# A change to a kernel

A Trainium2 kernel in raw Bass. Each change is traced through the code before it is run; then its result is given, and at the end why.

## The inputs

From the reference program:

~~~python
kernel_name = 'mk_gps_d1_gnn_r8_3ffd64'
~~~

The reference program's inputs, by name, type and shape:

~~~text
x: float32 [6250, 256]
src: int32 [106250]
dst: int32 [106250]
edge_weight: float32 [106250]
L0_gnn_weight: float32 [256, 256]
L0_mix_Wqkv: float32 [1536, 256]
L0_mix_Wout: float32 [256, 512]
L0_mix_bout: float32 [256]
L0_ffn_gate_w: float32 [256, 16]
L0_ffn_gate_b: float32 [16]
L0_ffn_w1: float32 [16, 256, 512]
L0_ffn_b1: float32 [16, 512]
L0_ffn_w2: float32 [16, 512, 256]
L0_ffn_b2: float32 [16, 256]
L0_ffn_gamma: float32 [256]
L0_ffn_beta: float32 [256]
~~~

## The kernel

This version passes the check below. Parts that the changes do not touch are left out, as marked.

~~~python
from contextlib import ExitStack
import concourse.bass as bass
from concourse import mybir
F32 = mybir.dt.float32
I32 = mybir.dt.int32
U32 = mybir.dt.uint32
ALU = mybir.AluOpType
ACT = mybir.ActivationFunctionType
AX = mybir.AxisListType
P = 128
N = 6250
D = 256
KD = D // P
CH = 7
NC = 7
NT = NC * CH
# ... lines 17 to 23 left out
GT = 3
WIN = 4
W = P // WIN
BT = GT * WIN
TILES = -(-EDGES // P)
NB = -(-TILES // BT)
NG = NB * WIN
ET = NB * BT
GW = 448
NW = NP // GW
ACT_ROWS = 5
E, F = 16, 512
FC = F // P
TS = 128
# ... lines 38 to 44 stand in the diff
NPOS = [(2 * n + E * (TS - 1)) // TS for n in ROWS_OF]
SURE = [-(-2 * n // TS) for n in ROWS_OF]
POS0 = [sum(NPOS[:p]) for p in range(NPART + 1)]
NPOSITIONS = POS0[NPART]
PART = [max(p for p in range(NPART) if PT[p] <= q) for q in range(NT)]
# ... lines 50 to 61 stand in the diff
def complete(q):
# ... lines 63 to 98 stand in the diff
        if not tiles or ready[tiles[0][0]] > b:
# ... lines 100 to 152 stand in the diff
GATES_BEFORE = [sum(b - a for o, (a, b) in enumerate(GROUPS) if _AT["gate", o] < _AT["mix", g]) for g in range(len(GROUPS))]
MIXES_BEFORE = [sum(b - a for o, (a, b) in enumerate(GROUPS) if _AT["mix", o] < _AT["gate", g]) for g in range(len(GROUPS))]
FIN_AT = {q: n for n, q in enumerate(q for f in FINS for q in range(*FIN[f]))}
assert MIXES == GATES == list(range(len(GROUPS)))
assert [w[1:] for w in ORDER if w[0] == "moe"] == [(p, j) for p in range(NPART) for j in range(NPOS[p])]
assert sorted(FIN_AT) == list(range(NT)) and FINS == [w[1] for w in ORDER if w[0] == "fin2"]
assert [w[1] for s in POOL_AFTER for w in s if w[0] == "pick"] == FINS
assert [w[1] for s in POOL_AFTER for w in s if w[0] == "scatter"] == list(range(NPART))
TURNS = [("kv", q) for q in range(NT)]
for _w in ORDER:
    if _w[0] in ("mix", "gate"):
        TURNS += [(_w[0], q) for q in range(*GROUPS[_w[1]])]
    if _w[0] == "rank":
# ... lines 166 to 172 stand in the diff
    return sum(g % 2 == s for g in range(POS0[p + 1]))
def rows_loaded(s, p):
    return sum(g % XB == s for g in range(POS0[p + 1]))
def gps_layer(nc, x, src, dst, first_dst, edge_w, gnn_w, wkv, wq, wout, bout, gate_w, gate_b,
# ... lines 177 to 179 left out
    ys = [nc.dram_tensor(f"results_by_slot{i}", (NPOS[i] * TS + (2 * P if i == NPART - 1 else 0), D), F32, kind="Internal").ap() for i in range(NPART)]
    with ExitStack() as ctx:
        def sb(name, shape, dt=F32):
            return ctx.enter_context(nc.sbuf_tensor(name, shape, dt))
        def sem(name):
            return ctx.enter_context(nc.semaphore(name))
        def sems(name, n):
            return [sem(f"{name}{i}") for i in range(n)]
        X2 = sb("X2", [P, NT, D])
        aggT = sb("aggT", [P, KD, NP])
# ... lines 190 to 196 stand in the diff
        KV_ROOM = KD * 2 * INNER + 2 * NJ * D + NJ * P + 3 * 2 * INNER
        MOE_ROOM = WB * (W1ROW + W2BROW) + 2 * (FC * TS + KD * TS) + XB * D
        room = sb("room", [P, max(KV_ROOM, MOE_ROOM)])
        def carve(space):
            at = [0]
            def take(*shape):
# ... lines 203 to 205 left out
                at[0] += n
                assert at[0] <= space.shape[1]
                piece = space[:, at[0] - n:at[0]]
# ... lines 209 to 217 left out
        ks = [take(INNER) for _ in range(2)]
        vs = [take(INNER) for _ in range(2)]
        take = carve(room[:, :])
        w1_sb = [take(W1ROW) for _ in range(WB)]
        w2_sb = [take(W2BROW) for _ in range(WB)]
        hT = [take(FC, TS) for _ in range(2)]
        xg = [take(D) for _ in range(XB)]
        xgT = [take(KD, TS) for _ in range(2)]
        R = E * MOST
        desk = sb("desk", [P, 6 * R + 2 * D + max(NPOS) * E])
        take = carve(desk[:, :])
# ... lines 229 to 234 stand in the diff
        relp = sb("relp", [P, NB])
        base_i = sb("base_i", [P, NB], I32)
        ident = sb("ident", [P, P])
        iota = sb("iota", [P, P])
# ... lines 239 to 241 left out
        bout_b = sb("bout_b", [P, D])
        gamma_b = sb("gamma_b", [P, D])
        beta_b = sb("beta_b", [P, D])
        gb_b = sb("gb_b", [P, E])
        logits = sb("logits", [P, MG, E])
        top8 = sb("top8", [P, MG, 8])
        top8_i = sb("top8_i", [P, MG, 8], U32)
        top = sb("top", [P, 2, NT])
# ... lines 250 to 255 stand in the diff
        f_r = sb("f_r", [P, FG])
        kv_var = [sb(f"kv_var{i}", [P, 2 * HEADS]) for i in range(2)]
        kv_r = sb("kv_r", [P, 2 * HEADS])
        kv_s = sb("kv_s", [P, HEADS])
        eps_t = sb("eps_t", [P, 1])
        slot_f = sb("slot_f", [P, 2, NT])
# ... lines 262 to 276 stand in the diff
        base_w = flat[:, NG:2 * NG]
        lowest = flat[:, 2 * NG:2 * NG + NB]
        base_b = flat[:, 2 * NG + NB:2 * NG + 2 * NB]
        ahead_w = flat[:, 2 * NG + 2 * NB:3 * NG + 2 * NB]
        gen_room = ring[:, GT:, :].rearrange("p a d -> p (a d)")
        iota_gen = gen_room[:, 0:GW]
        Sgen = gen_room[:, GW:(1 + GT) * GW].rearrange("p (t w) -> p t w", t=GT)
        ps = ctx.enter_context(nc.psum_tensor("ps", [P, 8, 512], F32))
        acc = [ps[:, i, 0:D] for i in range(2)]
        placed = [ps[:, i, D:2 * D] for i in range(2)]
        tps = ps[:, 2, 0:D]
        rps = [ps[:, 2, i * E * MOST:(i + 1) * E * MOST] for i in range(2)]
        dotps = ps[:, 3, :].rearrange("p (j e) -> p j e", j=NJ)
        wide = [ps[:, 4 + 2 * i:6 + 2 * i, :].rearrange("p a b -> p (a b)") for i in range(2)]
        lps = [ps[:, 3 + i, 0:D] for i in range(2)]
# ... lines 292 to 300 left out
        x_in = sems("x_in", NC + 1)
# ... lines 302 to 311 left out
        gen_gathered = sems("gen_gathered", GT)
# ... lines 313 to 316 left out
        gathered = sems("gathered", 2)
        compared = sem("compared")
        selected = sem("selected")
        batch_done = sem("batch_done")
        acc_copied = sem("acc_copied")
        pm_ready = sem("pm_ready")
        placed_done = sem("placed_done")
        agg_added = sem("agg_added")
        turned = sem("turned")
# ... lines 326 to 333 left out
        k_scaled = sem("k_scaled")
        dots_done = sem("dots_done")
        bd_done = sem("bd_done")
        t1_done = sem("t1_done")
# ... lines 338 to 344 stand in the diff
        y_bn = sem("y_bn")
        y_stats = sem("y_stats")
        y_std = sem("y_std")
        y_recip = sem("y_recip")
# ... lines 349 to 356 left out
        zero_out = sem("zero_out")
        scattered = sem("scattered")
        w_done = sem("w_done")
        xg_in = sems("xg_in", XB)
        xg_turned = sem("xg_turned")
        xg_copied = sem("xg_copied")
        w1_in = sems("w1_in", WB)
        w2_in = sems("w2_in", WB)
        l1_done = sem("l1_done")
        relu_done = sem("relu_done")
# ... lines 367 to 373 stand in the diff
        f_stats = sem("f_stats")
        f_std = sem("f_std")
# ... lines 376 to 382 stand in the diff
        def after_turn_used(eng, n):
            m = n - 2
            while m >= 0 and TURNS[m][0] == "rank":
                m -= 2
            if m >= 0:
                kind, q = TURNS[m]
                if kind == "kv":
                    eng.wait_ge(kv_done, q + 1)
                elif kind == "mix":
                    eng.wait_ge(mixed, MIX_AT[q] + 1)
                else:
                    eng.wait_ge(gated, GATE_AT[q] + 1)
        def where_taken(eng, p, j, work, done):
            g = POS0[p] + j
# ... lines 397 to 404 stand in the diff
                eng.sem_inc(done, 1)
        def run(stages, slot):
            for stage in SLOTS[slot]:
                if stage[0] in stages:
                    stages[stage[0]](*stage[1:])
        TABLES = [(dstrel[:, :].bitcast(I32), dst), (first_i, first_dst.to_broadcast([P, NG]))]
        CONSTS = [(ew[:, :], edge_w), (src_sb[:, :], src), (wkv_sb, wkv)]
        LATER = [(wq_sb, wq), (wout_sb, wout), (gnn_sb[:, :, :], gnn_w), (gate_sb[:, :, :], gate_w),
                 (bout_b[:, :], bout.to_broadcast([P, D])), (gamma_b[:, :], gamma.to_broadcast([P, D])),
                 (beta_b[:, :], beta.to_broadcast([P, D])), (gb_b[:, :], gate_b.to_broadcast([P, E]))]
# ... lines 415 to 418 left out
        def _(sp):
            sp.dma_start(X2[:, 0:2, :], rows_of(x, 0, 2)).then_inc(x_in[0], 16)
            sp.dma_start(X2[:, 2:CH, :], rows_of(x, 2, CH - 2)).then_inc(x_in[NC], 16)
            for o, i in TABLES:
                sp.dma_start(o, i).then_inc(tables_in, 16)
            for c in range(1, NC):
                sp.dma_start(X2[:, c * CH:(c + 1) * CH, :], rows_of(x, c * CH, CH)).then_inc(x_in[c], 16)
            for o, i in CONSTS:
                sp.dma_start(o, i).then_inc(consts_in, 16)
            for c in range(NC):
                sp.wait_ge(normed, ACT_ROWS * (c + 1))
                sp.wait_ge(dve_normed, c + 1)
                sp.dma_start(rows_of(table, c * CH, CH), X2[:, c * CH:(c + 1) * CH, :]).then_inc(table_out, 16)
# ... lines 432 to 466 left out
            def moe(p, j):
                if j == 0:
                    sp.wait_ge(slots_done, p + 1)
                    load_weights(p, 0)
                    sp.wait_ge(scattered, 32 * PT[p + 1])
# ... lines 472 to 476 left out
                load_weights(p, j + 2)
            def store(f):
                for i, q in enumerate(range(*FIN[f])):
                    sp.wait_ge(f_done, FIN_AT[q] + 1)
# ... lines 481 to 493 stand in the diff
            pool.memset(ones[:], 1.0).then_inc(pool_consts, 1)
            pool.memset(eps_t[:], EPS).then_inc(pool_consts, 1)
            pool.memset(aggT[:, :, :], 0.0).then_inc(pool_consts, 1)
            pool.memset(bd, 0.0).then_inc(pool_consts, 1)
# ... lines 498 to 507 left out
            ends = [b for b in range(1, NB) if begun(b) != begun(b - 1)] + [NB]
            for b0, b1 in zip([0] + ends, ends):
                low = pool.memset(lowest[:, b0:b1], float(begun(b0) * P))
# ... lines 511 to 514 left out
            with pool.If(bad > 0):
                with pool.Fori(0, NG) as g:
                    pool.wait_ge(gen_idx_in, 16 * (g + 1))
                    pool.sem_inc(pool_past)
                    for t in range(GT):
                        pool.indirect_dma_start(
                            out=ring[:, t, :], out_offset=None, in_=table,
# ... lines 522 to 524 left out
            def scatter(p):
                pool.wait_ge(slots_done, p + 1)
                pool.wait_ge(y_normed, GATE_AT[PT[p + 1] - 1] + 1)
                if p == 0:
                    pool.wait_ge(zero_out, 16 * 3)
# ... lines 530 to 532 left out
                for q in range(PT[p], PT[p + 1]):
                    for k in range(2):
                        pool.indirect_dma_start(
                            out=xs[p % 2], out_offset=bass.IndirectOffsetOnAxis(ap=slot_i[:, k, q:q + 1], axis=0),
                            in_=X2[:, q, :], in_offset=None).then_inc(scattered, 16)
            def pick(f):
                p, i = PART[FIN[f][0]], fin_buffer(f)
# ... lines 540 to 546 stand in the diff
                            out=pk[i][k][:, n, :], out_offset=None, in_=ys[p],
                            in_offset=bass.IndirectOffsetOnAxis(ap=slot_i[:, k, q:q + 1], axis=0),
                        ).then_inc(picked[i], 16)
            pool.wait_ge(consts_in, 16 * len(CONSTS))
            for b in range(NB):
                after(pool, batch_done, b - 1)
                for m in range(min(BT, TILES - b * BT)):
                    pool.indirect_dma_start(
                        out=ring[:, b % 2 * BT + m, :], out_offset=None, in_=table,
                        in_offset=bass.IndirectOffsetOnAxis(ap=src_sb[:, b * BT + m:b * BT + m + 1], axis=0),
                    ).then_inc(gathered[b % 2], 16)
                for stage in POOL_AFTER[b]:
                    {"scatter": scatter, "pick": pick}[stage[0]](stage[1])
            for stage in POOL_AFTER[NB]:
                {"scatter": scatter, "pick": pick}[stage[0]](stage[1])
        @block.scalar
        def _(act):
# ... lines 564 to 570 stand in the diff
                    act.activation(X2[:, q, :], X2[:, q, :], ACT.Identity, bias=nmr[:, q:q + 1],
                                   scale=rstd[:, q:q + 1]).then_inc(normed, 1)
            act.wait_ge(pool_consts, 11)
            def copy_turned(kind, q):
                n = TURN_AT[kind, q]
                act.wait_ge(turned, n + 1)
                after_turn_used(act, n)
                act.copy(tT[n % 2][:, :], tps).then_inc(turn_copied, 1)
            def zero_rows(t, rows):
                act.dma_start(t.rearrange("(p a) d -> p a d", p=P),
                              zeros.unsqueeze(1).to_broadcast([P, rows // P, D])).then_inc(zero_out, 16)
            def root(q):
                act.wait_ge(kv_var_done, q + 1)
                act.activation(kv_var[q % 2][:, :], kv_var[q % 2][:, :], ACT.Sqrt, bias=eps_t[:],
                               scale=1.0 / DH).then_inc(kv_std_done, 1)
            def kv(q):
                if q == 0:
                    copy_turned("kv", 0)
                if q + 1 < NT:
                    copy_turned("kv", q + 1)
# ... lines 591 to 593 left out
                after(act, kv_var_done, q)
                act.activation(sq, wide[q % 2], ACT.Square).then_inc(kv_squared, 1)
                after(act, dots_done, q - 1)
                act.copy(vs[q % 2], wide[q % 2][:, INNER:]).then_inc(v_copied, 1)
                if q in (2, 6):
                    zero_rows(xs[q // 4][:, :], XROWS[q // 4])
                if q == 10:
                    zero_rows(ys[NPART - 1][DUMMY:, :], 2 * P)
            def mid(_):
                root(NT - 1)
                act.wait_ge(t1_done, 1)
                act.copy(T1, wide[0].rearrange("p (j d) -> p j d", j=NJ)).then_inc(t1_copied, 1)
                act.wait_ge(m_done, 1)
                act.copy(M[:, :, :], wide[1][:, 0:KD * D].rearrange("p (k d) -> p k d", k=KD)).then_inc(m_copied, 1)
# ... lines 608 to 614 stand in the diff
                act.activation(rstd[:, a:b], mv[:, a:b, 1], ACT.Sqrt, bias=eps_t[:]).then_inc(y_std, 1)
                act.wait_ge(y_rstd, g + 1)
                def row(q):
                    act.wait_ge(w_done, GATE_AT[q] + 1)
                    act.activation(X2[:, q, :], X2[:, q, :], ACT.Identity, bias=nmr[:, q:q + 1],
                                   scale=rstd[:, q:q + 1]).then_inc(y_normed, 1)
                row(a)
                for q in range(a, b):
                    if q + 1 < b:
                        row(q + 1)
                    copy_turned("gate", q)
            def rank(p):
                nt = PT[p + 1] - PT[p]
                act.wait_ge(exp_in, p + 1)
                p1 = prob[:, 1, PT[p]:PT[p + 1]]
                act.activation(p1, p1, ACT.Exp).then_inc(exp_done, 1)
                act.wait_ge(turned, TURN_AT["rank", p] + 1)
                act.copy(before_me[:, 0:E * nt], rps[0][:, 0:E * nt])
                act.copy(tot[:, 0:E * nt], rps[1][:, 0:E * nt]).then_inc(turn_copied, 1)
            def xg_copy(g):
                act.wait_ge(xg_turned, g + 1)
                after(act, l1_done, g - 1)
                act.copy(xgT[g % 2], xgps.rearrange("p (k t) -> p k t", k=KD)).then_inc(xg_copied, 1)
# ... lines 638 to 641 left out
            def moe(p, j):
# ... lines 643 to 646 left out
                if j + 1 < NPOS[p]:
                    xg_copy(g + 1)
                def relu():
                    act.wait_ge(l1_done, g + 1)
                    after(act, l2_done, g - 1)
# ... lines 652 to 658 left out
                if j + 1 == NPOS[p]:
                    store_y(p, j)
            def fin2(f):
                n = FIN[f][1] - FIN[f][0]
                act.wait_ge(f_stats, FINS.index(f) + 1)
                act.activation(f_r[:, 0:n], f_mv[:, 0:n, 1], ACT.Sqrt, bias=eps_t[:]).then_inc(f_std, 1)
# ... lines 665 to 672 stand in the diff
            def stats_chunk(c):
                for j in range(CH):
                    if j == 0:
                        dve.wait_ge(x_in[c], 16)
                    if c == 0 and j == 2:
                        dve.wait_ge(x_in[NC], 16)
                    dve.bn_stats(bn[:, j, :], X2[:, c * CH + j, :])
                dve.drain()
                for j in range(CH):
                    dve.bn_aggr(mv[:, c * CH + j, :], bn[:, j, :])
                dve.drain().then_inc(stats_done, 1)
# ... lines 684 to 690 stand in the diff
                dve.drain().then_inc(rstd_done, 1)
                for q in range(c * CH + ACT_ROWS, (c + 1) * CH):
                    ins = dve.tensor_scalar(X2[:, q, :], X2[:, q, :], rstd[:, q:q + 1], nmr[:, q:q + 1],
                                            ALU.mult, ALU.add)
# ... lines 695 to 703 left out
            dve.tensor_copy(dstrel[:, :], dstrel[:, :].bitcast(I32))
            dve.drain()
            w3 = base_w.rearrange("p (b w) -> p b w", w=WIN)
            dve.tensor_tensor(w3, w3, lowest.unsqueeze(2).to_broadcast([P, NB, WIN]), ALU.max)
            dve.drain()
            dve.tensor_scalar(base_b, w3[:, :, 0], float(NP - P), None, ALU.min)
# ... lines 710 to 768 left out
            def select(b):
                cols = slice(b * BT, (b + 1) * BT)
                after(dve, batch_done, b - 1)
                dve.tensor_tensor(S[b % 2][:, :, :], iota[:, 0:W].unsqueeze(1).to_broadcast([P, BT, W]),
                                  dstrel[:, cols].unsqueeze(2).to_broadcast([P, BT, W]), ALU.is_equal).then_inc(compared, 1)
                after(dve, placed_done, b - 1)
                dve.tensor_scalar(Pm[b % 2][:, :], iota[:, :], relp[:, b:b + 1], None, ALU.is_equal).then_inc(pm_ready, 1)
                dve.wait_ge(compared, b + 1)
                dve.tensor_tensor(S[b % 2][:, :, :], S[b % 2][:, :, :],
                                  ew[:, cols].unsqueeze(2).to_broadcast([P, BT, W]), ALU.mult).then_inc(selected, 1)
            def add(b):
                start = dve.value_load(base_i[0:1, b:b + 1], min_val=0, max_val=NP - P)
                dve.wait_ge(placed_done, b + 1)
                after(dve, agg_added, b)
                win = aggT[:, :, bass.ds(start, P)]
                dve.tensor_tensor(win, win, placed[b % 2].rearrange("p (k n) -> p k n", k=KD), ALU.add).then_inc(agg_added, 1)
            def scale_k(q):
                dve.wait_ge(kv_std_done, q + 1)
                dve.reciprocal(kv_r[:, :], kv_var[q % 2][:, :]).then_inc(kv_r_done, 1)
                dve.wait_ge(kv_r_done, q + 1)
                dve.tensor_tensor(kv_s[:, :], kv_r[:, 0:HEADS], kv_r[:, HEADS:], ALU.mult).then_inc(kv_s_done, 1)
                dve.wait_ge(kv_s_done, q + 1)
                after(dve, dots_done, q - 1)
                dve.tensor_tensor(ks[q % 2].rearrange("p (h d) -> p h d", d=DH),
                                  wide[q % 2][:, 0:INNER].rearrange("p (h d) -> p h d", d=DH),
                                  kv_s[:, :].unsqueeze(2).to_broadcast([P, HEADS, DH]), ALU.mult).then_inc(k_scaled, 1)
            def kv(q):
# ... lines 796 to 798 left out
                dve.tensor_reduce(kv_var[q % 2][:, :], sq.rearrange("p (h d) -> p h d", d=DH), AX.X,
                                  ALU.add).then_inc(kv_var_done, 1)
            def mid(_):
                scale_k(NT - 1)
                dve.wait_ge(dots_done, NT)
                for a in range(2):
                    half = slice(a * DH, (a + 1) * DH)
                    dve.tensor_scalar(bd[half, :, half], dotps[half, :, half], 1.0 / N, None, ALU.mult).then_inc(bd_done, 1)
                dve.wait_ge(later_in, 16 * len(LATER))
# ... lines 808 to 815 stand in the diff
                def last(q):
                    dve.tensor_tensor(last_add[q], X2[:, q, :].rearrange("p (k n) -> p k n", k=KD),
                                      beta_b[:, :].rearrange("p (k n) -> p k n", k=KD), ALU.add).then_inc(w_done, 1)
                biased(a)
                for q in range(a, b):
                    if q + 1 < b:
# ... lines 822 to 828 stand in the diff
                dve.wait_ge(y_bn, MIX_AT[b - 1] + 1)
                for q in range(a, b):
                    agg = dve.bn_aggr(mv[:, q, :], bn[:, q - a, :])
                agg.then_inc(y_stats, 1)
                for q in range(a, b):
                    last(q)
            def gate(g):
                a, b = GROUPS[g]
                dve.wait_ge(y_std, g + 1)
                dve.reciprocal(rstd[:, a:b], rstd[:, a:b]).then_inc(y_recip, 1)
                dve.wait_ge(y_recip, g + 1)
                dve.scalar_tensor_tensor(out=nmr[:, a:b], in0=mv[:, a:b, 0], scalar=-1.0, in1=rstd[:, a:b],
                                         op0=ALU.mult, op1=ALU.mult).then_inc(y_rstd, 1)
                for q in range(a, b):
                    dve.wait_ge(gated, GATE_AT[q] + 1)
                    dve.tensor_tensor(logits[:, q - a, :], gps[GATE_AT[q] % 2][:, 0:E], gb_b[:, :], ALU.add).then_inc(logit_done, 1)
# ... lines 845 to 853 left out
                dve.drain()
            def views(p):
                nt = PT[p + 1] - PT[p]
                return nt, slice(PT[p], PT[p + 1]), [t[:, 0:E * nt] for t in (H1, H2, Hs, before_me, scan, tot)]
            def rank(p):
                nt, cols, (h1, h2, hs, _, _, _) = views(p)
                dve.tensor_tensor(prob[:, 1, cols], top[:, 1, cols], top[:, 0, cols], ALU.subtract).then_inc(exp_in, 1)
                for k, h in enumerate((h1, h2)):
                    dve.tensor_tensor(h.rearrange("p (e i) -> p e i", e=E), iota[:, 0:E].unsqueeze(2).to_broadcast([P, E, nt]),
                                      slot_f[:, k, cols].unsqueeze(1).to_broadcast([P, E, nt]), ALU.is_equal)
                pidx, pad = small[:, 128:129], small[:, 129:130]
                if p == NPART - 1:
                    dve.tensor_scalar(pad, pidx, float(P - PADDED), None, ALU.is_ge)
                    dve.drain()
                    dve.tensor_scalar(small[:, 131:132], pad, -1.0, 1.0, ALU.mult, ALU.add)
                    dve.drain()
                    for h in (h1, h2):
                        h3 = h.rearrange("p (e i) -> p e i", e=E)
                        dve.tensor_scalar(h3[:, :, nt - 1], h3[:, :, nt - 1], small[:, 131:132], None, ALU.mult)
                dve.drain()
                dve.tensor_tensor(hs, h1, h2, ALU.add).then_inc(hot_done, 1)
            def slots(p):
                nt, cols, (h1, h2, hs, mine, sc, tt) = views(p)
                npos, pos0 = NPOS[p], POS0[p]
                sc3, tt3 = [t.rearrange("p (e i) -> p e i", e=E) for t in (sc, tt)]
                dve.wait_ge(turn_copied, TURN_AT["rank", p] + 1)
                dve.tensor_tensor_scan(sc, tt, tt, 0.0, ALU.add, ALU.max)
# ... lines 881 to 884 left out
                dve.tensor_tensor(cnt[:, 1:E], ends[:, 1:E], ends[:, 0:E - 1], ALU.subtract)
                dve.drain()
                cnt_i = small[:, 96:112].bitcast(I32)
                dve.tensor_scalar(cnt_i, cnt, float(TS - 1), None, ALU.add)
# ... lines 889 to 893 left out
                dve.tensor_tensor_scan(aend, pads, pads, 0.0, ALU.add, ALU.max)
# ... lines 895 to 897 left out
                cmp = cmp_t[0:1, 0:npos, :]
                dve.tensor_tensor(cmp, iota[0:1, 0:npos].unsqueeze(2).to_broadcast([1, npos, E]),
                                  aend[0:1].unsqueeze(1).to_broadcast([1, npos, E]), ALU.is_ge)
                dve.drain()
                dve.tensor_scalar(adj, adj, float(TS), None, ALU.mult)
                dve.tensor_tensor(sc, sc, tt, ALU.subtract)
                row = hs[0:1, 0:npos]
# ... lines 905 to 912 stand in the diff
                dve.tensor_scalar(used, row, float(E), None, ALU.is_lt)
                dve.drain()
                dve.tensor_tensor(sc3, sc3, adj.unsqueeze(2).to_broadcast([P, E, nt]), ALU.add)
                dve.scalar_tensor_tensor(out=fresh[:, pos0 + WB:pos0 + npos], in0=same, scalar=0.5, in1=used[:, WB:],
                                         op0=ALU.is_lt, op1=ALU.mult)
                dve.drain()
                dve.tensor_tensor(mine, mine, sc, ALU.add)
                dve.drain()
                for h in (h1, h2):
                    dve.tensor_tensor(h, h, mine, ALU.mult)
                dve.drain()
                for k, h in enumerate((h1, h2)):
                    dve.tensor_reduce(slot_f[:, k, cols], h.rearrange("p (e i) -> p i e", e=E), AX.X, ALU.add)
                dve.drain()
                if p == NPART - 1:
                    pidx, pad, dummy = small[:, 128:129], small[:, 129:130], small[:, 130:131]
                    dve.tensor_scalar(dummy, pidx, 2.0, float(DUMMY), ALU.mult, ALU.add)
                    dve.drain()
                    for k in range(2):
                        dve.tensor_scalar(small[:, 132 + k:133 + k], dummy, float(k), None, ALU.add)
# ... lines 933 to 946 left out
            def moe_y(p, j):
# ... lines 948 to 951 left out
                dve.tensor_tensor(yo[s], ops, w2_sb[g % WB][:, W2ROW:], ALU.add).then_inc(y_done, 1)
# ... lines 953 to 957 left out
            def fin1(f):
                a, b = FIN[f]
                i, n0 = fin_buffer(f), FIN_AT[a]
                dve.wait_ge(picked[i], 32 * (fin_before(f) + b - a))
                for n in range(b - a):
                    q, z = a + n, zt[i][:, n, :]
                    dve.scalar_tensor_tensor(out=z, in0=z, scalar=prob[:, 0, q:q + 1], in1=X2[:, q, :],
                                             op0=ALU.mult, op1=ALU.add).then_inc(f_half, 1)
                for n in range(b - a):
                    q, z = a + n, zt[i][:, n, :]
                    dve.wait_ge(f_half, n0 + n + 1)
                    dve.scalar_tensor_tensor(out=z, in0=pk[i][1][:, n, :], scalar=prob[:, 1, q:q + 1], in1=z,
                                             op0=ALU.mult, op1=ALU.add).then_inc(f_summed, 1)
                for n in range(b - a):
                    dve.wait_ge(f_summed, n0 + n + 1)
                    dve.bn_stats(f_bn[:, n, :], zt[i][:, n, :]).then_inc(f_bn_done, 1)
# ... lines 974 to 977 left out
            def fin2(f):
                a, b = FIN[f]
                i, n0 = fin_buffer(f), FIN_AT[a]
                dve.wait_ge(f_stats, FINS.index(f) + 1)
                for n in range(b - a):
                    z = zt[i][:, n, :]
                    dve.scalar_tensor_tensor(out=z, in0=z, scalar=f_mv[:, n, 0:1], in1=gamma_b[:, :],
                                             op0=ALU.subtract, op1=ALU.mult).then_inc(f_scaled, 1)
                dve.wait_ge(f_std, FINS.index(f) + 1)
                dve.reciprocal(f_r[:, 0:b - a], f_r[:, 0:b - a]).then_inc(f_recip, 1)
                dve.wait_ge(f_recip, FINS.index(f) + 1)
                for n in range(b - a):
# ... lines 990 to 992 left out
                    dve.scalar_tensor_tensor(out=z, in0=z, scalar=f_r[:, n:n + 1], in1=last_add[q],
                                             op0=ALU.mult, op1=ALU.add).then_inc(f_done, 1)
            select(0)
            for b in range(NB + 1):
                if b + 1 < NB:
                    select(b + 1)
                if b:
                    add(b - 1)
                run({"kv": kv, "mid": mid, "mix": mix, "gate": gate, "rank": rank, "slots": slots, "moe": moe,
                     "fin1": fin1, "fin2": fin2}, b)
        @block.tensor
        def _(pe):
            def edges(b):
                pe.wait_ge(selected, b + 1)
                pe.wait_ge(gathered[b % 2], 16 * sum(min(BT, TILES - o * BT) for o in range(b % 2, b + 1, 2)))
                after(pe, agg_added, b - 1)
                for t in range(GT):
                    for w in range(WIN):
                        m = w * GT + t
                        mm = pe.matmul(acc[b % 2][w * W:(w + 1) * W, :], S[b % 2][:, m, :], ring[:, b % 2 * BT + m, :],
                                       start=(t == 0), stop=(t == GT - 1), skip_group_check=True,
                                       tile_position=(0, w * W))
                mm.then_inc(batch_done, 1)
            def place(b):
# ... lines 1017 to 1023 stand in the diff
                n = TURN_AT[kind, q]
                after(pe, turn_copied, n)
                for k in range(KD):
                    mm = pe.transpose(tps[:, k * P:(k + 1) * P], rows[:, k * P:(k + 1) * P], ident[:])
                mm.then_inc(turned, 1)
            def kv_mm(q):
                n = TURN_AT["kv", q]
                pe.wait_ge(turn_copied, n + 1)
                after(pe, k_scaled, q - 1)
                after(pe, v_copied, q - 1)
                for h in range(2):
                    for k in range(KD):
                        mm = pe.matmul(wide[q % 2][:, h * 512:(h + 1) * 512], tT[n % 2][:, k * P:(k + 1) * P],
                                       wkv_sb[:, k, h * 512:(h + 1) * 512], start=(k == 0), stop=(k == KD - 1))
                mm.then_inc(kv_done, 1)
            def dots(q):
                pe.wait_ge(k_scaled, q + 1)
                pe.wait_ge(v_copied, q + 1)
                for a in range(NJ):
                    mm = pe.matmul(dotps[:, a, :], vs[q % 2][:, a * P:(a + 1) * P], ks[q % 2][:, a * P:(a + 1) * P],
                                   start=(q == 0 and a == 0), stop=False, skip_group_check=True)
                mm.then_inc(dots_done, 1)
            def kv(q):
# ... lines 1047 to 1053 left out
            def mid(_):
# ... lines 1055 to 1058 left out
                for a in range(NJ):
                    mm = pe.matmul(wide[0][:, a * D:(a + 1) * D], bd[:, a, :], wout_sb[:, a, :], start=True, stop=True)
                mm.then_inc(t1_done, 1)
                pe.wait_ge(t1_copied, 1)
                for k in range(KD):
                    for a in range(NJ):
                        mm = pe.matmul(wide[1][:, k * D:(k + 1) * D], wq_sb[:, a, k * P:(k + 1) * P], T1[:, a, :],
                                       start=(a == 0), stop=(a == NJ - 1))
                mm.then_inc(m_done, 1)
                pe.wait_ge(m_copied, 1)
            def mix(g):
                a, b = GROUPS[g]
                turn("mix", a, X2[:, a, :])
                for q in range(a, b):
# ... lines 1073 to 1076 left out
                    pe.wait_ge(agg_added, complete(q))
# ... lines 1078 to 1081 left out
                    for k in range(KD):
                        mm = pe.matmul(lps[n % 2], aggT[:, k, q * P:(q + 1) * P], gnn_sb[:, k, :], start=False, stop=(k == KD - 1))
                    mm.then_inc(mixed, 1)
            def gate(g):
# ... lines 1086 to 1090 left out
                for q in range(a, b):
# ... lines 1092 to 1097 left out
                    for k in range(KD):
                        mm = pe.matmul(gps[n % 2], tT[t % 2][:, k * P:(k + 1) * P], gate_sb[:, k, :],
                                       start=(k == 0), stop=(k == KD - 1))
                    mm.then_inc(gated, 1)
            def rank(p):
# ... lines 1103 to 1105 left out
                for k, by in enumerate((upper, ones)):
                    mm = pe.matmul(rps[k][:, 0:E * nt], by[:, :], Hs[:, 0:E * nt], start=True, stop=True, skip_group_check=True)
                mm.then_inc(turned, 1)
            def xg_turn(g):
                pe.wait_ge(xg_in[g % XB], 16 * (g // XB + 1))
                after(pe, xg_copied, g)
                for k in range(KD):
                    mm = pe.transpose(xgps[:, k * TS:(k + 1) * TS], xg[g % XB][:, k * P:(k + 1) * P], ident[:])
                mm.then_inc(xg_turned, 1)
            def layer1(p, j):
                g, s = POS0[p] + j, (POS0[p] + j) % 2
                def products():
# ... lines 1118 to 1120 left out
                    for f in range(FC):
                        for k in range(KD):
                            mm = pe.matmul(hps[:, f * TS:(f + 1) * TS], w1_sb[g % WB][:, k * F + f * P:k * F + (f + 1) * P],
                                           xgT[s][:, k, :], start=(k == 0), stop=(k == KD - 1))
                    mm.then_inc(l1_done, 1)
                where_taken(pe, p, j, products, l1_done)
            def layer2(p, j):
                g, s = POS0[p] + j, (POS0[p] + j) % 2
                def products():
# ... lines 1130 to 1132 left out
                    for f in range(FC):
                        mm = pe.matmul(ops, hT[s][:, f, :], w2_sb[g % WB][:, f * D:(f + 1) * D], start=(f == 0), stop=(f == FC - 1))
                    mm.then_inc(l2_done, 1)
# ... lines 1136 to 1156 left out
            with pe.If(bad > 0):
                with pe.Fori(0, NG) as g:
                    with pe.Fori(0, NW) as v:
# ... lines 1160 to 1163 left out
                        for t in range(GT):
                            for f in range(KD):
                                mm = pe.matmul(ps[:, 4 + f, 0:GW], ring[:, t, f * P:(f + 1) * P], Sgen[:, t, :],
                                               start=(t == 0), stop=(t == GT - 1), skip_group_check=True)
                        mm.then_inc(gen_done, 1)
# ... lines 1169 to 1219 left out
~~~

## The check

Each version is built for the chip and then run in the instruction-level simulator with its race detector on. The run must end, and the outputs must be finite and agree with the reference within bounds. A version can fail by a data race, a semaphore race, a deadlock, NaN or inf, wrong values, a read of memory that it has not written, or a refusal by the build. The simulator fills memory that was never written with NaN and refuses most reads of bytes that still belong to an earlier tile.

## Change 1, to the kernel above

~~~diff
--- before.py
+++ after.py
@@ -38,7 +38,7 @@
 W1ROW = KD * F + FC
 W2ROW = FC * D
 W2BROW = W2ROW + D
-PT = (0, 14, 26, 35, 42, NT)
+PT = (0, 16, 30, 42, NT)
 NPART = len(PT) - 1
 MOST = max(b - a for a, b in zip(PT, PT[1:]))
 ROWS_OF = [min(N, PT[p + 1] * P) - PT[p] * P for p in range(NPART)]
@@ -50,12 +50,11 @@
 XROWS = [max(NPOS[i::2]) * TS + 2 * P for i in range(2)]
 DUMMY = NPOS[-1] * TS
 WB = 3
-XA = 6
 XB = 4
 MG = 2
 GROUPS = [(a + i, min(a + i + MG, b)) for a, b in zip(PT, PT[1:]) for i in range(0, b - a, MG)]
-FG = 4
-FB = 3
+FG = 2
+EB, TB = 1, 6
 FIN = [(a + i, min(a + i + FG, b)) for a, b in zip(PT, PT[1:]) for i in range(0, b - a, FG)]
 FIN_OF = [[f for f in range(len(FIN)) if PART[FIN[f][0]] == p] for p in range(NPART)]
 SLACK = 6
@@ -63,36 +62,45 @@
     return min(NB, -(-(EDGES * P * (q + 1) + N * P * SLACK) // (N * P * BT)))
 def begun(b):
     return sum(complete(q) <= b for q in range(NT))
-GATHER, EDGES_PE, KV_PE, MID_PE, MIX_PE, GATE_PE, TAKEN_PE, LEFT_PE = 1.254, 2.1, 5.0, 11.0, 2.1, 1.0, 3.75, 1.5
-LAG = 3.0
+GATHER, SCATTER = 1.254, 1.28
+EDGES_PE, KV_PE, MID_PE, MIX_PE, GATE_PE, TAKEN_PE, LEFT_PE = 2.4, 5.0, 11.0, 2.2, 1.0, 3.9, 1.6
+LAG, BEHIND = 6.0, 8.0
 def plan():
     slots = [[] for _ in range(NB + 1)]
     pool = [[] for _ in range(NB + 1)]
-    kvs = list(range(NT))
-    mixes, gates, routes = list(range(len(GROUPS))), [], []
-    tiles, ready = [], {}
-    landed, now = 0.0, 0.0
-    todo, begun_fins = list(range(len(FIN))), []
-    def emit(work, b, part_ready):
-        if routes:
-            what, p = routes.pop(0)
+    kvs, mixes, gates, routes = list(range(NT)), list(range(len(GROUPS))), [], []
+    tiles, ready, mixed_at, over = [], {}, {}, {}
+    fins, opened = list(range(len(FIN))), []
+    now, landed = 0.0, 0.0
+    def pool_time(b):
+        n = sum(2 * (PT[w[1] + 1] - PT[w[1]]) if w[0] == "scatter" else 2 * (FIN[w[1]][1] - FIN[w[1]][0]) for w in pool[b])
+        return SCATTER * n
+    def gate_due(b, hurry):
+        if not gates:
+            return False
+        return hurry or now >= mixed_at[gates[0]] + BEHIND
+    def one(work, b, hurry):
+        if routes and (hurry or now >= routes[0][2]):
+            what, p, _ = routes.pop(0)
             work.append((what, p))
             if what == "slots":
-                ready[p] = b + 4
-                pool[min(b + 3, NB)].append(("scatter", p))
+                at = min(b + 2 - (not tiles), NB)
+                ready[p] = at + 1
+                pool[at].append(("scatter", p))
                 tiles.extend((p, j) for j in range(NPOS[p]))
             return 0.5
-        if len(gates) > 1 or gates and not (mixes and complete(GROUPS[mixes[0]][1] - 1) <= b):
+        if gate_due(b, hurry):
             g = gates.pop(0)
             work.append(("gate", g))
             if GROUPS[g][1] in PT:
                 p = PART[GROUPS[g][0]]
-                routes.extend([("rank", p), ("slots", p)])
+                routes.extend([("rank", p, now + 4.0), ("slots", p, now + 8.0)])
             return GATE_PE * (GROUPS[g][1] - GROUPS[g][0])
-        if mixes and complete(GROUPS[mixes[0]][1] - 1) <= b:
+        if mixes and complete(GROUPS[mixes[0]][1] - 1) <= b and len(gates) < 3:
             g = mixes.pop(0)
             gates.append(g)
             work.append(("mix", g))
+            mixed_at[g] = now + MIX_PE
             return MIX_PE * (GROUPS[g][1] - GROUPS[g][0])
         return 0.0
     def expert(work, b):
@@ -100,53 +108,77 @@
             return 0.0
         p, j = tiles.pop(0)
         work.append(("moe", p, j))
+        if j == NPOS[p] - 1:
+            over[p] = b
         return TAKEN_PE if j < SURE[p] + 9 else LEFT_PE
+    free_from = [0] * EB
     for b in range(NB):
         landed += GATHER * BT
         now = max(now, landed) + EDGES_PE
-        until = landed + GATHER * (BT + sum(2 * (PT[w[1] + 1] - PT[w[1]]) for w in pool[b])) + LAG
+        until = landed + GATHER * BT + pool_time(b) + LAG
+        work = slots[b]
+        for f, at in opened:
+            if at == b:
+                work.append(("fin1", f))
+        if fins and PART[FIN[fins[0]][0]] in over and over[PART[FIN[fins[0]][0]]] < b and b + 5 < NB:
+            buffer = len(opened) % EB
+            if free_from[buffer] <= b + 1:
+                f = fins.pop(0)
+                pool[b + 1].append(("pick", f))
+                opened.append((f, b + 3))
+                free_from[buffer] = b + 5
         while now < until:
             before = now
             if kvs:
-                slots[b].append(("kv", kvs.pop(0)))
+                work.append(("kv", kvs.pop(0)))
                 now += KV_PE
                 if not kvs:
                     slots[b + 1].append(("mid", 0))
                 continue
             if ("mid", 0) in slots[b + 1]:
                 break
-            if slots[b] == [("mid", 0)]:
+            if work == [("mid", 0)]:
                 now += MID_PE
-            now += emit(slots[b], b, ready)
-            now += expert(slots[b], b)
+            now += one(work, b, False)
+            now += expert(work, b)
+            if now == before:
+                now += one(work, b, True)
             if now == before:
                 break
-        landed += GATHER * sum(2 * (PT[w[1] + 1] - PT[w[1]]) for w in pool[b])
-    tail = slots[NB]
-    while mixes or gates or routes:
-        emit(tail, NB - 1 if False else NB, ready)
-        if len(tiles) and ready[tiles[0][0]] < NB + 3:
-            expert(tail, NB + 3)
-    def next_fin():
-        if begun_fins:
-            tail.append(("fin2", begun_fins.pop()))
-        if todo and (PART[FIN[todo[0]][0]] < (tiles[0][0] if tiles else NPART)):
-            begun_fins.append(todo[0])
-            tail.append(("fin1", todo.pop(0)))
-    while tiles:
-        next_fin()
-        for _ in range(3):
-            expert(tail, NB + 4)
-    while todo or begun_fins:
-        next_fin()
-    picks = [("pick", w[1]) for w in tail if w[0] == "fin1"]
-    pool[NB] = [w for w in pool[NB] if w[1] < NPART - 1] + picks[:2] + [("scatter", NPART - 1)] + picks[2:]
+        work += [("fin2", f) for f, at in opened if at == b]
+        landed += pool_time(b)
+    tail, end, last = slots[NB], pool[NB], NPART - 1
+    assert not end
+    rows_at, waiting, closing = None, [], []
+    while mixes or gates or routes or tiles or fins or waiting or closing:
+        before = now
+        if mixes or gates or routes:
+            now += one(tail, NB, not tiles)
+            if end and end[-1] == ("scatter", last):
+                landed = max(landed, now) + 2 * SCATTER * (NT - PT[last])
+                rows_at, ready[last] = landed + 4.0, 0
+        if tiles and (tiles[0][0] < last or rows_at is not None and now >= rows_at):
+            now += expert(tail, NB + 9)
+        if closing:
+            tail.append(("fin2", closing.pop()))
+        elif waiting and waiting[0][1] <= now:
+            closing.append(waiting[0][0])
+            tail.append(("fin1", waiting.pop(0)[0]))
+        while fins and len(waiting) < 4 and PART[FIN[fins[0]][0]] in over and (rows_at is not None or len(waiting) < 2):
+            f = fins.pop(0)
+            end.append(("pick", f))
+            landed = max(landed, now + (4.0 if PART[FIN[f][0]] == last else 0.0)) + 2 * SCATTER * (FIN[f][1] - FIN[f][0])
+            waiting.append((f, landed + 3.0))
+        if now == before:
+            now += 1.0
+        assert now < 5000.0
     return slots, pool
 SLOTS, POOL_AFTER = plan()
 ORDER = [w for s in SLOTS for w in s]
 MIXES = [w[1] for w in ORDER if w[0] == "mix"]
 GATES = [w[1] for w in ORDER if w[0] == "gate"]
 FINS = [w[1] for w in ORDER if w[0] == "fin1"]
+EARLY_FINS = sum(w[0] == "fin1" for b in range(NB) for w in SLOTS[b])
 MIX_AT = {q: n for n, q in enumerate(q for g in MIXES for q in range(*GROUPS[g]))}
 GATE_AT = {q: n for n, q in enumerate(q for g in GATES for q in range(*GROUPS[g]))}
 _AT = {w[:2]: n for n, w in enumerate(ORDER)}
@@ -166,7 +198,8 @@
         TURNS.append(("rank", _w[1]))
 TURN_AT = {t: n for n, t in enumerate(TURNS)}
 def fin_buffer(f):
-    return FINS.index(f) % FB
+    n = FINS.index(f)
+    return n % EB if n < EARLY_FINS else EB + (n - EARLY_FINS) % TB
 def fin_before(f):
     return sum(FIN[g][1] - FIN[g][0] for g in FINS[:FINS.index(f)] if fin_buffer(g) == fin_buffer(f))
 def positions_with(s, p):
@@ -190,7 +223,7 @@
         ring = sb("ring", [P, 2 * BT, D])
         S = [sb(f"S{i}", [P, BT, W]) for i in range(2)]
         Pm = [sb(f"Pm{i}", [P, P]) for i in range(2)]
-        accs = [sb(f"accs{i}", [P, D]) for i in range(2)]
+        accs = sb("accs", [P, D])
         tT = [sb(f"tT{i}", [P, D]) for i in range(2)]
         gnn_sb = sb("gnn_sb", [P, KD, D])
         M = sb("M", [P, KD, D])
@@ -229,6 +262,7 @@
         H1, H2, Hs, before_me, scan, tot = [take(R) for _ in range(6)]
         cmp_t = take(max(NPOS), E)
         yo = [take(D) for _ in range(2)]
+        fin_room = sb("fin_room", [P, EB * 2 * FG, D])
         dstrel = sb("dstrel", [P, ET])
         ew = sb("ew", [P, ET])
         src_sb = sb("src_sb", [P, ET], I32)
@@ -250,6 +284,7 @@
         bn = sb("bn", [P, CH, 6])
         mv = sb("mv", [P, NT, 2])
         rstd = sb("rstd", [P, NT])
+        std0 = sb("std0", [P, NT])
         nmr = sb("nmr", [P, NT])
         f_bn = sb("f_bn", [P, FG, 6])
         f_mv = sb("f_mv", [P, FG, 2])
@@ -262,15 +297,15 @@
         prob = sb("prob", [P, 2, NT])
         slot_i = sb("slot_i", [P, 2, NT], I32)
         etab = sb("etab", [1, NPOSITIONS], I32)
-        taken = sb("taken", [1, NPOSITIONS], I32)
         fresh = sb("fresh", [1, NPOSITIONS], I32)
         small = sb("small", [P, 144])
         flag = sb("flag", [1, 1], I32)
         idx_gen = sb("idx_gen", [P, GT], I32)
         dst_gen = sb("dst_gen", [P, GT])
         last_add = [aggT[:, :, q * P:(q + 1) * P] for q in range(NT)]
-        pk = [[ring[:, (2 * i + k) * FG:(2 * i + k + 1) * FG, :] for k in range(2)] for i in range(FB)]
-        zt = [pk[i][0] for i in range(FB)]
+        pk = [[fin_room[:, (2 * i + k) * FG:(2 * i + k + 1) * FG, :] for k in range(2)] for i in range(EB)]
+        pk += [[ring[:, (2 * i + k) * FG:(2 * i + k + 1) * FG, :] for k in range(2)] for i in range(TB)]
+        zt = [p[0] for p in pk]
         zeros = desk[:, 0:D]
         flat = desk[:, D:]
         first_i = flat[:, 0:NG].bitcast(I32)
@@ -338,7 +373,6 @@
         t1_copied = sem("t1_copied")
         m_done = sem("m_done")
         m_copied = sem("m_copied")
-        x_again = sems("x_again", XA)
         x_biased = sem("x_biased")
         mixed = sem("mixed")
         x2_done = sem("x2_done")
@@ -367,7 +401,7 @@
         l2_done = sem("l2_done")
         y_done = sem("y_done")
         ys_out = sems("ys_out", 2)
-        picked = sems("picked", FB)
+        picked = sems("picked", EB + TB)
         f_half = sem("f_half")
         f_summed = sem("f_summed")
         f_bn_done = sem("f_bn_done")
@@ -376,7 +410,7 @@
         f_recip = sem("f_recip")
         f_scaled = sem("f_scaled")
         f_done = sem("f_done")
-        f_out = sems("f_out", FB)
+        f_out = sems("f_out", EB + TB)
         def after(eng, s, n):
             if n > 0:
                 eng.wait_ge(s, n)
@@ -397,8 +431,8 @@
             if j < SURE[p]:
                 work()
                 return
-            some = eng.value_load(taken[0:1, g:g + 1], min_val=0, max_val=1)
-            with eng.If(some > 0):
+            expert = eng.value_load(etab[0:1, g:g + 1], min_val=0, max_val=E)
+            with eng.If(expert < E):
                 work()
             with eng.Else():
                 eng.wait_ge(done, g)
@@ -481,13 +515,19 @@
                     sp.dma_start(out[q * P:(q + 1) * P, :], zt[fin_buffer(f)][:, i, :]).then_inc(f_out[fin_buffer(f)], 16)
             late = []
             def fin2(f):
-                for o in late:
-                    store(o)
-                late[:] = [f]
+                if FINS.index(f) >= EARLY_FINS:
+                    for o in late:
+                        store(o)
+                    late.clear()
+                late.append(f)
             for b in range(NB + 1):
+                for f in late:
+                    store(f)
+                late.clear()
                 run({"moe": moe, "fin2": fin2}, b)
-            store(late[0])
-            for i in range(FB):
+            for f in late:
+                store(f)
+            for i in range(EB + TB):
                 sp.wait_ge(f_out[i], 16 * sum(FIN[f][1] - FIN[f][0] for f in FINS if fin_buffer(f) == i))
         @block.gpsimd
         def _(pool):
@@ -540,7 +580,8 @@
                 for s in range(2):
                     pool.wait_ge(ys_out[s], 16 * positions_with(s, p))
                 after(pool, f_out[i], 16 * fin_before(f))
-                pool.wait_ge(batch_done, NB)
+                if i >= EB:
+                    pool.wait_ge(batch_done, NB)
                 for n, q in enumerate(range(*FIN[f])):
                     for k in range(2):
                         pool.indirect_dma_start(
@@ -564,7 +605,7 @@
             act.wait_ge(pool_consts, 2)
             for c in range(NC):
                 act.wait_ge(stats_done, c + 1)
-                act.activation(rstd[:, c * CH:(c + 1) * CH], mv[:, c * CH:(c + 1) * CH, 1], ACT.Sqrt,
+                act.activation(std0[:, c * CH:(c + 1) * CH], mv[:, c * CH:(c + 1) * CH, 1], ACT.Sqrt,
                                bias=eps_t[:]).then_inc(std_done, 1)
                 act.wait_ge(rstd_done, c + 1)
                 for q in range(c * CH, c * CH + ACT_ROWS):
@@ -608,7 +649,6 @@
             def mix(g):
                 for q in range(*GROUPS[g]):
                     copy_turned("mix", q)
-                    act.dma_start(X2[:, q, :], x[q * P:(q + 1) * P, :]).then_inc(x_again[q % XA], 16)
             def gate(g):
                 a, b = GROUPS[g]
                 act.wait_ge(y_stats, g + 1)
@@ -665,8 +705,8 @@
             for b in range(NB + 1):
                 if b < NB:
                     act.wait_ge(batch_done, b + 1)
-                    after(act, placed_done, b - 1)
-                    act.copy(accs[b % 2][:, :], acc[b % 2]).then_inc(acc_copied, 1)
+                    after(act, placed_done, b)
+                    act.copy(accs[:, :], acc[b % 2]).then_inc(acc_copied, 1)
                 run({"kv": kv, "mid": mid, "mix": mix, "gate": gate, "rank": rank, "moe": moe, "fin2": fin2}, b)
         @block.vector
         def _(dve):
@@ -684,7 +724,7 @@
             def scale_chunk(c):
                 cols = slice(c * CH, (c + 1) * CH)
                 dve.wait_ge(std_done, c + 1)
-                dve.reciprocal(rstd[:, cols], rstd[:, cols])
+                dve.reciprocal(rstd[:, cols], std0[:, cols])
                 dve.drain()
                 dve.scalar_tensor_tensor(out=nmr[:, cols], in0=mv[:, cols, 0], scalar=-1.0, in1=rstd[:, cols],
                                          op0=ALU.mult, op1=ALU.mult)
@@ -808,8 +848,9 @@
             def mix(g):
                 a, b = GROUPS[g]
                 def biased(q):
-                    dve.wait_ge(x_again[q % XA], 16 * (q // XA + 1))
-                    dve.tensor_tensor(X2[:, q, :], X2[:, q, :], bout_b[:, :], ALU.add).then_inc(x_biased, 1)
+                    dve.wait_ge(turned, TURN_AT["mix", q] + 1)
+                    dve.scalar_tensor_tensor(out=X2[:, q, :], in0=X2[:, q, :], scalar=std0[:, q:q + 1], in1=bout_b[:, :],
+                                             op0=ALU.mult, op1=ALU.add).then_inc(x_biased, 1)
                 def stats(q):
                     dve.wait_ge(x2_done, MIX_AT[q] + 1)
                     dve.bn_stats(bn[:, q - a, :], X2[:, q, :]).then_inc(y_bn, 1)
@@ -822,7 +863,8 @@
                         biased(q + 1)
                     dve.wait_ge(mixed, MIX_AT[q] + 1)
                     dve.wait_ge(x_biased, MIX_AT[q] + 1)
-                    dve.tensor_tensor(X2[:, q, :], X2[:, q, :], lps[MIX_AT[q] % 2], ALU.add).then_inc(x2_done, 1)
+                    dve.scalar_tensor_tensor(out=X2[:, q, :], in0=X2[:, q, :], scalar=mv[:, q, 0:1], in1=lps[MIX_AT[q] % 2],
+                                             op0=ALU.add, op1=ALU.add).then_inc(x2_done, 1)
                     if q > a:
                         stats(q - 1)
                 stats(b - 1)
@@ -905,8 +947,7 @@
                 dve.tensor_reduce(row, cmp, AX.X, ALU.add)
                 dve.drain()
                 dve.tensor_tensor(adj, adj, cnt, ALU.subtract)
-                dve.tensor_scalar(etab[:, pos0:pos0 + npos], row, float(E - 1), None, ALU.min)
-                dve.tensor_scalar(taken[:, pos0:pos0 + npos], row, float(E), None, ALU.is_lt)
+                dve.tensor_copy(etab[:, pos0:pos0 + npos], row)
                 same = Hs[0:1, 64:64 + npos - WB]
                 dve.tensor_tensor(same, row[:, WB:], row[:, 0:npos - WB], ALU.is_equal)
                 used = cmp_t[0:1, 0:3, :].rearrange("p a b -> p (a b)")[:, 0:npos]
@@ -1017,7 +1058,7 @@
                 pe.wait_ge(acc_copied, b + 1)
                 pe.wait_ge(pm_ready, b + 1)
                 for k in range(KD):
-                    mm = pe.matmul(placed[b % 2][:, k * P:(k + 1) * P], accs[b % 2][:, k * P:(k + 1) * P], Pm[b % 2][:, :],
+                    mm = pe.matmul(placed[b % 2][:, k * P:(k + 1) * P], accs[:, k * P:(k + 1) * P], Pm[b % 2][:, :],
                                    start=True, stop=True, skip_group_check=True)
                 mm.then_inc(placed_done, 1)
             def turn(kind, q, rows):
~~~

### Trace

1. The hunks, in order.
- `PT = (0, 16, 30, 42, NT)`: NPART 4, MOST 16, R 256; NPOS, XROWS, `desk`, `rps` and `ys` change.
- `XA` and `FB` go; FG 2, EB 1, TB 6.
- `plan()` is rewritten: early fin1/fin2/pick inside the batch loop, a new tail.
- `EARLY_FINS`, `fin_buffer`: early fins use buffer 0, later ones 1..6.
- `accs` becomes one buffer; `fin_room` [P,4,256] and `std0` are new; `taken` goes.
- `pk`: buffer 0 in `fin_room`, six in `ring`; `picked` and `f_out` have 7 semaphores each; `x_again` goes.
- `where_taken` loads `etab` with `max_val=E`.
- SP flushes stores at each slot; `pick` skips `batch_done` for i = 0.
- ACT writes Sqrt into `std0`, drops the reload of x, and waits `placed_done` b; DVE reads `std0`.
- DVE `mix` rebuilds x from `std0` and `mv`; `etab` is written unclamped; PE `place` reads `accs`.

2. Shapes. Each `rps` is 256 columns, so two fill bank 2 exactly (512). The highest `ring` slice has i = 5, k = 1: rows 22:24, and 2·BT = 24. ROWS_OF = 2048, 1792, 1536, 874, so NPOS = 6128//128 = 47, 43, 39, 29. `same = Hs[0:1, 64:64 + npos - WB]` ends at 108, clear of `row` at 0:47. `used` holds 48 columns against npos 47. All are in range.

3. SBUF growth in bytes per partition. Old ROWS_OF[0] = 1792 gave NPOS 43 and R 224. `desk`: 6·32·4 = 768 plus 4·16·4 = 256. `fin_room` +4096, `std0` +196, `accs` −1024. `taken` was 43+39+33+29+29 = 173 entries, −692. `etab` and `fresh` shrink to 158 entries, −120. Net growth is about 3.5 KiB. INNER and other sizes are left out, so the total cannot be formed; the removals suggest a tight budget, which is unquantified.

4. Single `accs`. ACT at b waits `placed_done` ≥ b, so place(b−1) has finished reading before the copy. PE `place(b)` waits `acc_copied` b+1. Is there a cycle? With b = 5, ACT needs `batch_done` 6 and `placed_done` 5. Place(4) needs `acc_copied` 5, given at the head of ACT's slot 4. DVE's `add(b - 1)` already waits `placed_done` b ahead of `run(..., b)`, so place(b−1) must already come before any PE work that depends on slot b. The PE loop is left out; the DVE line shows the same position is reachable.

5. Rebuilt residual. X2 holds (x−mean)·rstd. `biased` gives X2·std0 + bout, then (· + mean) + lps, equal to x + bout + lps up to rounding. `std0` is written once per chunk by ACT, and DVE observed it through `std_done`. Is `mv[:, q, 0]` still the mean of x? `bn_aggr(mv[:, q, :], ...)` overwrites it only after `dve.wait_ge(y_bn, MIX_AT[b - 1] + 1)`, which follows `x2_done` for each q through `stats`. Other groups touch only their own columns. Both operand forms are legal: one PSUM input `lps`, an fp32 SBUF pointer scalar, all starting at partition 0.

6. Waits lost with the reload. The old DMA followed `copy_turned("mix", q)`, so X2[q] was overwritten only after the PE transpose. The new `dve.wait_ge(turned, TURN_AT["mix", q] + 1)` gives that order directly; `turned` is incremented only by PE matmuls, and the Trainium skill, "PSUM — Partial Sum Buffer", states that these complete in program order. The table store from X2 finishes before the gathers, and PE mix waits `agg_added` ≥ complete(q) behind them. `biased(q+1)` does not itself wait on `mixed` for q+1, but `biased(a)` follows DVE's `add(b - 1)`, which sits behind batch b−1's gathers of `table`. Pool's wait on `table_out` is left out. Can `biased(q + 1)` deadlock? It needs the turn of q+1 before the DVE add of q; ACT and PE produce it as they did for `x_again`. `x_biased` closes the same-engine read-after-write.

7. Unclamped `etab`. `row` sums 16 comparisons, so it lies in 0..16. For p = 0 the padded tile count is at most 47 and usually smaller; trailing positions get 16. `where_taken` allows this with `max_val=E` and `expert < E`, the old `taken`. The other reader is `load_weights`, whose lines are left out and unchanged. `fresh` is multiplied by `used[:, WB:]`, so positions j ≥ 3 that are unused have fresh 0. Positions 0..2 lie below SURE (32, 28, 24, 14) and are always used. The printed lines therefore show that a weight load gated by `fresh` never meets 16; whether the load of `etab` itself is gated or bounded at E−1 is not visible. `tensor_copy` fp32 to int32 of small integers replaces a `tensor_scalar` with the same conversion; the drain after `tensor_reduce` orders its read of `row`.

8. Early fins and `last_add`. `last_add[q]` is aggT columns of tile q, written by `last(q)` in mix and read in fin2. Could a later `add(b)` window still cover those columns while fin2 reads them? `lowest` = begun(b0)·P bounds `base_b` from below, so windows after complete(q) start beyond tile q, apart from the clamp to NP−P, which touches only tile 48, complete at NB or nearly. Both accesses are on DVE, and `last` already wrote these columns mid-loop.

9. Buffer 0 cycle. A fin opened at b: pick at the end of Pool slot b+1, fin1 at the head of slot b+3, fin2 at its end, `free_from` = b+5. The SP store is issued at the head of SP slot b+4. The next open needs b+5 ≤ b'+1, so b' ≥ b+4, and its pick is at Pool slot b+5 with `f_out[0]` ≥ 16·fin_before. Store needs DVE's slot b+3 and SP's passage through slot b+3; neither needs Pool beyond gathers b+4 (DVE slot b+3 needs add(b+2)). The pick waits `ys_out` for part p, whose last moe is in a slot < b. `b + 5 < NB` keeps at = b+3 inside the loop, so every opened fin closes. With one open fin at a time, `f_mv`, `f_r` and FINS order hold. `picked[0]` is waited at its full count 32·(fin_before + b − a), and the next picks cannot start before the store.

10. Scatter timing. at = b+1 or b+2, ready = at+1. Pool scatter(p) at slot `at` waits `slots_done`, produced in slot b ≤ at−1, which needs gathers up to b+1 at most; those are issued before. A moe in slot at+1 waits on SP `scattered`, issued before gathers at+1. The wait for `xs[p % 2]` reuse is left out: scatter(p) needs part p−2's loads, and if tiles of p−2 were planned later than `at` Pool would block. Part 0's 47 moes against routing of part 2 after tile 41 completes (late in the loop) make this unlikely; EDGES is left out, and it is not counted here.

11. Tail. `assert not end` needs no in-loop slots stage with at = NB; this depends on EDGES. Reuse distance is 6 buffers; at most 4 waiting plus 1 closing are outstanding. A pick reusing fin n−6's buffer: when n is appended, waiting ≤ 3, so fins up to n−4 have had fin1, n−5 has had fin2, and SP stores n−6 at fin2(n−5), already in the order. Picks placed before the last scatter belong to finished parts. Pool waits `batch_done` NB for ring buffers.

12. Weighing. No printed line gives a certain fault. Open risks, by when they are met: the plan assertions or SBUF space at build, `etab` = 16 reaching the unseen `load_weights`, a schedule deadlock on `xs`. The riskiest new access is DVE's in-place write of X2[q] in `biased`, closed by `dve.wait_ge(turned, TURN_AT["mix", q] + 1)`. The forecast is a pass, with moderate confidence.

Verdict before the run: it passes the check (chance of passing: 57 in 100).

### Result

The version failed with a data race.

~~~text
RaceCondition: Single-core race (core 0)
WRITE(desk) without proper synchronization with prior op READ(desk) that updates zero_out to 16, but this WRITE only waited on zero_out >= 0. The prior op is SDMA packets on HWDGE queue of Activation (qActDynamicHW) engines 0,1,2,3,4,5,6,7,8,9,10,11,12,13,14,15 (#0 on engine 0).
Prior Instruction I-9787 : ACT DMACopy out=[dt.float32@rows_by_slot0_set:[[256, 6272], [1, 1], [1, 256]]] in=[dt.float32@desk_set:[[2800, 128], [0, 49], [1, 256]]] queue=qActDynamicHW mode=Copy oob_is_err=True cce_op=AluOpType.bypass single_packet=False ant_dge_precooked=False  update:S[zero_out]+=16
Current Instruction I-15205 : DVE TensorTensor out=[dt.float32@desk_set:[[2800, 128], [1, 256]]] in=[dt.float32@iota_set:[[128, 128], [1, 16], [0, 16]], dt.float32@slot_f_set:[[98, 128], [0, 16], [1, 16]]] op=AluOpType.is_equal 
~~~

## Trying a fix

The message pairs ACT's zero-fill of `rows_by_slot0`, which reads `desk` (49 broadcasts of 256 columns), with I-15205. That is the first `is_equal` of `rank(0)`: `nt` is 16, and its 256-column output is `H1`, the very columns of `zeros = desk[:, 0:D]`. DVE waited on `zero_out` for nothing. Before the change, `mix` waited on `x_again`, whose DMAs followed the fills on ACT's queue; on each ring a later packet's write follows an earlier packet's read, so that wait likely supplied the order. Removing the reload removed it. Pool's wait for `16 * 3` comes in `scatter(0)`, after `slots_done`, too late for `H1`. DVE must wait for all three fills (q = 2, 6, 10) before its first `H1` write. Later parts follow in DVE order; the other printed desk pieces lie outside columns 0 to 255.

~~~diff
--- before.py
+++ after.py
@@ -901,4 +901,6 @@
                 nt, cols, (h1, h2, hs, _, _, _) = views(p)
                 dve.tensor_tensor(prob[:, 1, cols], top[:, 1, cols], top[:, 0, cols], ALU.subtract).then_inc(exp_in, 1)
+                if p == 0:
+                    dve.wait_ge(zero_out, 16 * 3)
                 for k, h in enumerate((h1, h2)):
                     dve.tensor_tensor(h.rearrange("p (e i) -> p e i", e=E), iota[:, 0:E].unsqueeze(2).to_broadcast([P, E, nt]),
~~~

Three fills raise `zero_out` to 48, and only their full completion meets the wait, so every read of `zeros` has ended before `H1` is written. ACT issues the fills in `kv` stages 2, 6 and 10, ahead of any mix or rank, so no cycle arises; no space is added. What may still show is a fault that the race hid: `etab` equal to 16 in the left-out `load_weights`, or the reuse of `xs`. A pass is the likelier outcome. Chance of passing: 77 in 100.

The patched version passed the check.

The run confirms that DVE's wait for all three fills closes the race; the patched version was not run on a chip. The patch cures the fault and keeps the whole change. The full count is not excess order, because each fill reads `zeros`. It gives up only overlap of `rank(0)` with a fill still in flight. A `zeros` tile outside `desk` would also mend it, at 1 KiB per partition, if SBUF has the room, which the printed lines do not show. Neither `etab` = 16 nor reuse of `xs` failed the check.

## Why change 1 failed

The deciding rule is in the Trainium skill, "DMA: Bandwidth & Descriptors": within one queue of one engine, a later descriptor's completion guarantees that an earlier one has finished reading, and a 128-partition DMA uses all 16 engines. The removed reload met both conditions. On a chip the failing version leaves the pair unordered too, but every kv stage from q = 3 to 48 lies between them, so harm is not settled.

The trace in hindsight. Step 6, "Waits lost with the reload", was incomplete. Its sentence holds for `X2`, but it covered only the buffer that the reload wrote: "The new `dve.wait_ge(turned, TURN_AT["mix", q] + 1)` gives that order directly". It assumed that `x_again` ordered nothing but `X2`, and did not ask which earlier DMAs on ACT's queue that wait also covered.

No step visited `zeros`, although step 1 listed `desk` as changed and step 3 resized it. The alias and the waits on `zero_out` were both in printed lines.

Step 12's "No printed line gives a certain fault" is therefore false. The counts in steps 2 and 7 and the single items of step 3 recount correctly; those items sum to 3480 bytes (3.4 KiB, not 3.5), and step 3 missed the 72 bytes that `f_bn`, `f_mv` and `f_r` give up with FG = 2. The open risks of step 12 (plan assertions, SBUF space, `etab` = 16, deadlock on `xs`) did not stop the patched version, whose patch touches none of them.

To carry over. When a DMA and the wait on its semaphore are removed, list the earlier DMAs on the same issuing queue, and check that every later write to their sources, by the waiting engine or by work behind it, is still ordered after their reads. Any chain of waits will do that starts from the full completion count of such a DMA, or of a later DMA on the same queue and the same engines. Include sources that alias a carved scratch buffer under another name.
